# A change to a kernel

A Trainium2 kernel in raw Bass. Each change is traced through the code before it is run; then its result is given, and at the end why.

## The kernel

This version passes the check below. Parts that the changes do not touch are left out, as marked.

~~~python
from contextlib import ExitStack
import concourse.bass as bass
from concourse import mybir
ALU = mybir.AluOpType
ACT = mybir.ActivationFunctionType
F32 = mybir.dt.float32
F16 = mybir.dt.float16
I32 = mybir.dt.int32
P = 128
SLOPE = 0.2
EPS = 1e-5
MASKED = -1.0e30
WS = 256.0
TS = 16.0
BF16 = mybir.dt.bfloat16
AX_X = mybir.AxisListType.X
ds = bass.ds
class Apart:
    def __init__(self, phase):
        self.held, self.phase = {}, phase
    def __call__(self, eng):
        if eng not in self.held:
            self.held[eng] = eng.alloc_register(f"{self.phase}_held")
            eng.reg_mov(self.held[eng], 1)
        eng.reg_alu(self.held[eng], self.held[eng], 1, ALU.max)
    def end(self, eng, passed):
        if eng in self.held:
            eng.wait_ge(passed, self.held[eng])
def attention_phase(nc, k, x, adj, w_src, w_dst, attn_b, gate_w, gate_b):
    B, N, H = x.shape
    E = gate_w.shape[1]
    TPB = N // P
    NT = B * TPB
    HT = TPB // 2
    KT = H // P
    resid, ident, ident16, ones = k.resid, k.ident, k.ident16, k.ones
    ctx = ExitStack()
    with ctx:
        def sb(name, shape, dt=F32):
            return ctx.enter_context(nc.sbuf_tensor(name, shape, dt))
        def ps(name, shape, dt=F32):
            return ctx.enter_context(nc.psum_tensor(name, shape, dt))
        def sem(name):
            return ctx.enter_context(nc.semaphore(name))
# ... lines 45 to 50 left out
        gate_raw = sb("gate_raw", [P, KT, E])
        gate_parts = sb("gate_parts", [P, 2, KT, E], F16)
# ... lines 53 to 59 stand in the diff
        dots_junk = sb("dots_junk", [P, 4, H], mybir.dt.bfloat16)
        diag = sb("diag", [P, 4, P])
# ... lines 62 to 82 left out
        x_in = sem("x_in")
# ... lines 84 to 112 left out
        rstd2_ready = sem("rstd2_ready")
        ln2_ready = sem("ln2_ready")
# ... lines 115 to 122 stand in the diff
        gate_ready = sem("gate_ready")
        logits_ready = sem("logits_ready")
        LAST_LAG = 16
        PEELED = 2
        apart = Apart("attention")
        def phase1(eng, step, last=1):
# ... lines 129 to 142 left out
        block = ctx.enter_context(nc.Block())
        @block.sync
        def _(sp):
# ... lines 146 to 151 left out
            def step(b, t, valid, more):
                if t < TPB:
                    load(b, t, more)
                g, j = tile_of(b, t, 15)
                if valid(g):
                    sp.wait_ge(lo_ready, g + 1)
                    sp.dma_start(k.token_x[ds(g, 1)].rearrange("t p c -> p (t c)"), parts[:, j % 4, :]
# ... lines 159 to 169 stand in the diff
                if t == 1 and more >= 2:
                    sp.wait_ge(x_in, (b + 2) * 16)
                    sp.dma_start(resid[:, ds((b + 2) * TPB, TPB), :],
                                 x[ds(b + 2, 1)].rearrange("b (t p) h -> p (b t) h", p=P)).then_inc(x_in, 16)
                if not (isinstance(b, int) and b == 0):
                    sp.wait_ge(score_ready, (b - 1) * TPB + (t + 1))
                sp.dma_start(pen[:, t, :].bitcast(I32),
# ... lines 177 to 183 stand in the diff
        def _(pool):
# ... lines 185 to 191 stand in the diff
            pool.wait_ge(consts_ready, 3)
            nc.gpsimd.tensor_copy(ident16[:, :], ident[:, :]).then_inc(consts_ready, 1)
# ... lines 194 to 489 left out
def expert_phases(nc, k, sw1, sb1, sw2, sb2, sact, ew1, eb1, ew2, eb2, eact, out):
    E, H, I2 = ew1.shape
    I = I2 // 2
    KT = H // P
    IT = 2
    IP = I // IT
    B, N, _ = out.shape
    TPB = N // P
    NT = B * TPB
    ST = k.expert_x.shape[0] // P
# ... lines 500 to 505 stand in the diff
    with ctx:
        def sb(name, shape, dt=F32):
            return ctx.enter_context(nc.sbuf_tensor(name, shape, dt))
        def sem(name):
# ... lines 510 to 517 stand in the diff
            def rsb(name, shape, dt=F32):
                return rctx.enter_context(nc.sbuf_tensor(name, shape, dt))
            def rsem(name):
                return rctx.enter_context(nc.semaphore(name))
# ... lines 522 to 530 left out
            place = rsb("place", [P, E, NT])
            big = rsb("big", [P, ST, E])
            best = [rsb(f"best{i}", [P, NT]) for i in range(2)]
            pick = [rsb(f"pick{i}", [P, NT]) for i in range(2)]
# ... lines 535 to 543 stand in the diff
            upper_ready = rsem("upper_ready")
            counted = rsem("counted")
            prefixed = rsem("prefixed")
            gap_ready = rsem("gap_ready")
            odds_ready = rsem("odds_ready")
            soft_in = rsem("soft_in")
# ... lines 550 to 561 stand in the diff
                               allow_small_or_imprecise_dtypes=True).then_inc(made, 1)
# ... lines 563 to 568 stand in the diff
            @block.tensor
            def _(pe):
                pe.wait_ge(upper_ready, 1)
# ... lines 572 to 585 stand in the diff
                def link(ins):
                    count[0] += 1
                    ins.then_inc(chain, 1)
                    dve.wait_ge(chain, count[0])
                def over_tiles(a):
# ... lines 591 to 597 stand in the diff
                    link(nc.vector.tensor_tensor(hit[:, :, :], source[:, :, :], over_experts(best[i][:, :]), ALU.is_equal))
                    link(nc.vector.tensor_tensor(hit[:, :, :], hit[:, :, :], over_tiles(eid[:, :]), ALU.mult))
# ... lines 600 to 632 left out
                for i in range(2):
                    link(nc.vector.tensor_tensor(hit[:, :, :], chosen[i][:, :, :], place[:, :, :].rearrange("p e t -> p t e"),
# ... lines 635 to 669 stand in the diff
        sig = wsb("sig", [P, U, I])
# ... lines 671 to 677 stand in the diff
                    step(q, u, lambda n: n >= 0)
            with eng.Fori(PEELED, tiles // U) as q:
                for u in range(U):
                    step(q, u, lambda n: True)
            for u in range(U, U + lag):
                step(tiles // U - 1, u, lambda n: n < tiles)
        def since(n, before):
            return not isinstance(n, int) or n >= before
        class Signals:
            def __init__(self, name, enter):
                self.xT_raw = enter(nc.semaphore(name + "xT_raw"))
                self.xT_ready = enter(nc.semaphore(name + "xT_ready"))
                self.up_done = enter(nc.semaphore(name + "up_done"))
                self.gated_ready = enter(nc.semaphore(name + "gated_ready"))
                self.up_ready = enter(nc.semaphore(name + "up_ready"))
                self.sig_ready = enter(nc.semaphore(name + "sig_ready"))
                self.prod_ready = enter(nc.semaphore(name + "prod_ready"))
                self.hid_ready = enter(nc.semaphore(name + "hid_ready"))
                self.hidT_raw = enter(nc.semaphore(name + "hidT_raw"))
                self.hidT_high = enter(nc.semaphore(name + "hidT_high"))
# ... lines 698 to 724 stand in the diff
                        if since(n, 2):
                            pe.wait_ge(s.hidT_ready, n - 1)
# ... lines 727 to 744 stand in the diff
                        if since(n, 2):
                            pe.wait_ge(s.xT_ready, n - 1)
# ... lines 747 to 752 stand in the diff
                    n, b, v = at(q, u, 7)
                    if valid(n):
# ... lines 755 to 759 left out
                    if valid(n):
                        act.wait_ge(s.xT_raw, n + 1)
                        if since(n, U):
                            act.wait_ge(s.up_done, n - (U - 1))
# ... lines 764 to 770 stand in the diff
                        nc.scalar.activation(sig[:, v, :], gated[:, v, :], ACT.Sigmoid,
                                             scale=par[:, 5, ds(e, 1)]).then_inc(s.sig_ready, 1)
# ... lines 773 to 778 left out
                run_tiles(act, tiles, step, LAST)
            def vector_step(dve):
# ... lines 781 to 787 stand in the diff
                            dve.wait_ge(s.hid_ready, n - (U - 1))
                        nc.vector.tensor_scalar(gated[:, v, :], ps_h[b][:, 0:I], par[:, 2, ds(e, 1)], par[:, 0, ds(e, 1)],
# ... lines 790 to 798 left out
                    if valid(n):
                        dve.wait_ge(s.gated_ready, n + 1)
                        dve.wait_ge(s.up_ready, n + 1)
                        nc.vector.scalar_tensor_tensor(out=up[:, v, :], in0=up[:, v, :], scalar=par[:, 4, ds(e, 1)],
                                                       in1=gated[:, v, :], op0=ALU.add, op1=ALU.mult
# ... lines 804 to 810 stand in the diff
                            dve.wait_ge(s.hidT_raw, m - (U - 1))
# ... lines 812 to 827 left out
        with sctx:
            def ssem(name):
                return sctx.enter_context(nc.semaphore(name))
# ... lines 831 to 834 left out
            psums = psum_banks(sctx, "s_")
            s = Signals("s_", sctx.enter_context)
# ... lines 837 to 842 stand in the diff
            w1_high = ssem("w1_high")
            w1_ready = ssem("w1_ready")
            w2_high = ssem("w2_high")
# ... lines 846 to 851 left out
            def split(eng, e, nth):
# ... lines 853 to 860 left out
                else:
                    eng.wait_ge(w1_high, nth + 1)
                    for c in range(KT):
                        nc.vector.scalar_tensor_tensor(
                            out=w1[:, ds(e, 1), c, 1, :].rearrange("p e (two i) -> p (e two) i", two=2), in0=paired[:, c, :, :],
                            scalar=WS, in1=w1[:, ds(e, 1), c, 0, :].rearrange("p e (two i) -> p (e two) i", two=2),
                            op0=ALU.mult, op1=ALU.subtract).then_inc(w1_ready, 1)
                    eng.wait_ge(w2_high, nth + 1)
                    nc.vector.scalar_tensor_tensor(
# ... lines 870 to 876 stand in the diff
                eng.wait_ge(x_in[u], (q + 1) * 16)
            def add_shared(dve, s, q, u, n, bank):
                nc.vector.scalar_tensor_tensor(out=resid[:, ds(n, 1), :].rearrange("p t h -> p (t h)"), in0=bank[:, :],
# ... lines 880 to 886 stand in the diff
            def _(sp):
# ... lines 888 to 907 left out
                def step(q, u, valid):
                    n = q * U + u
                    if u == 0 and since(n, U):
                        sp.reg_alu(done, done, 32, ALU.add)
# ... lines 912 to 918 stand in the diff
                run_tiles(sp, NT, step, 0)
            @block.gpsimd
            def _(pool):
# ... lines 922 to 940 stand in the diff
            @block.tensor
            def _(pe):
                pe.wait_ge(two_ready, 2)
                pe.wait_ge(w1_ready, KT)
                pe.wait_ge(w2_ready, 1)
                pe.wait_ge(bias_ready, 32)
                tensor_run(pe)
            @block.scalar
            def _(act):
                act.wait_ge(bias_in, 64)
                nc.scalar.activation(bias_parts[:, 0, 0:I2].rearrange("p (two i) -> p two i", two=2),
                                     bias_raw[:, 0:I2].rearrange("p (i two) -> p two i", two=2), ACT.Copy,
                                     scale=WS).then_inc(bias_high, 1)
                nc.scalar.activation(bias_parts[:, 0, I2:I2 + H], bias_raw[:, I2:I2 + H], ACT.Copy,
                                     scale=YS).then_inc(bias_high, 1)
                split(nc.scalar, E, 0)
                scalar_run(act)
            @block.vector
            def _(dve):
                dve.wait_ge(bias_high, 2)
                nc.vector.scalar_tensor_tensor(out=bias_parts[:, 1, 0:I2].rearrange("p (two i) -> p two i", two=2),
                                               in0=bias_raw[:, 0:I2].rearrange("p (i two) -> p two i", two=2), scalar=WS,
                                               in1=bias_parts[:, 0, 0:I2].rearrange("p (two i) -> p two i", two=2),
                                               op0=ALU.mult, op1=ALU.subtract).then_inc(bias_low, 1)
                nc.vector.scalar_tensor_tensor(out=bias_parts[:, 1, I2:I2 + H], in0=bias_raw[:, I2:I2 + H], scalar=YS,
                                               in1=bias_parts[:, 0, I2:I2 + H],
                                               op0=ALU.mult, op1=ALU.subtract).then_inc(bias_low, 1)
                split(nc.vector, E, 0)
                vector_run(dve)
# ... lines 970 to 1004 stand in the diff
            @block.scalar
            def _(act):
                scalar_run(act)
            @block.vector
            def _(dve):
                vector_run(dve)
# ... lines 1011 to 1066 stand in the diff
                   ew1, eb1, ew2, eb2, eact, out):
    B, N, H = x.shape
    E, _, I2 = ew1.shape
    NT = B * N // P
    K = 2
# ... lines 1072 to 1079 stand in the diff
        k.ident = ctx.enter_context(nc.sbuf_tensor("ident", [P, P], F32))
        k.ident16 = ctx.enter_context(nc.sbuf_tensor("ident16", [P, P], F16))
        k.ones = ctx.enter_context(nc.sbuf_tensor("ones", [P, P], F32))
# ... lines 1083 to 1103 left out
~~~

## The check

Each version is built for the chip and then run in the instruction-level simulator with its race detector on. The run must end, and the outputs must be finite and agree with the reference within bounds. A version can fail by a data race, a semaphore race, a deadlock, NaN or inf, wrong values, a read of memory that it has not written, or a refusal by the build. The simulator fills memory that was never written with NaN and refuses most reads of bytes that still belong to an earlier tile. The race detector takes semaphore waits and drains, with what follows from them, as order. Queue order serves between TensorE's matmuls and transposes, except in the row-tile case below; on another engine it does not order a compute instruction's write after an earlier compute instruction's read, whatever the distance. It also counts as data races, when nothing orders them, two engines on one PSUM bank and 32-partition quadrant, reads included; two matmuls from different row tiles of one tiling mode into one bank and quadrant; and two Pool instructions in which different Q7 cores both read or both write the same 16 partitions, the cores being counted from each operand's start partition. A wait on an engine's compute instruction covers its earlier compute instructions. Most reads of SBUF or PSUM bytes last written under another tensor's name are refused, padding included.

## Change 1, to the kernel above

~~~diff
--- before.py
+++ after.py
@@ -53,7 +53,7 @@
         gate_row = sb("gate_row", [P, E])
         parts = sb("parts", [P, 4, 2 * H], F16)
         xT = sb("xT", [P, 2, 2 * KT, P], F16)
-        zeros = sb("zeros", [P, 2 * H], F16)
+        blank = sb("blank", [P, k.row], F16)
         w_rows = sb("w_rows", [P, 2, H])
         b_col = sb("b_col", [P, 1])
         b8_col = sb("b8_col", [P, 1])
@@ -115,8 +115,8 @@
         hi_ready = sem("hi_ready")
         lo_ready = sem("lo_ready")
         parts_out = [sem(f"parts_out{i}") for i in range(4)]
-        zeros_ready = sem("zeros_ready")
-        zeros_stored = sem("zeros_stored")
+        blank_ready = sem("blank_ready")
+        blanks_stored = sem("blanks_stored")
         gate_parts_ready = sem("gate_parts_ready")
         xT_raw = sem("xT_raw")
         xT_ready = sem("xT_ready")
@@ -159,11 +159,11 @@
                                  ).then_inc(parts_out[j % 4], 16)
             def load(b, t, more):
                 if t == 4:
-                    sp.wait_ge(zeros_ready, 1)
+                    sp.wait_ge(blank_ready, 4)
                     rows = k.expert_x.rearrange("(b t p) c -> b p t c", b=B, p=P)
                     sp.dma_start(rows[ds(b, 1)].rearrange("b p t c -> p (b t) c"),
-                                 zeros[:, :].rearrange("p (a c) -> p a c", a=1).broadcast_to([P, rows.shape[2], 2 * H])
-                                 ).then_inc(zeros_stored, 16)
+                                 blank[:, :].rearrange("p (a c) -> p a c", a=1).broadcast_to([P, rows.shape[2], k.row])
+                                 ).then_inc(blanks_stored, 16)
                 if t == 0 and isinstance(b, int) and b == 0:
                     sp.wait_ge(x_in, 16)
                     sp.dma_start(resid[:, TPB:2 * TPB, :], x[1].rearrange("(t p) h -> p t h", p=P)).then_inc(x_in, 16)
@@ -177,7 +177,7 @@
                              adj[ds(b, 1), t * P:(t + 1) * P, :].rearrange("b p n -> p (b n)")
                              ).then_inc(adj_in[t], 16)
             phase1(sp, step, last=2)
-            sp.wait_ge(zeros_stored, 16 * B)
+            sp.wait_ge(blanks_stored, 16 * B)
             for i in range(4):
                 sp.wait_ge(parts_out[i], 16 * NT // 4)
         @block.gpsimd
@@ -185,7 +185,12 @@
             nc.gpsimd.memset(ident[:, :], 0.0).then_inc(ident_zeroed, 1)
             nc.gpsimd.memset(ones[:, :], 1.0).then_inc(consts_ready, 1)
             nc.gpsimd.memset(mhalf[:, :], -0.5).then_inc(consts_ready, 1)
-            nc.gpsimd.memset(zeros[:, :], 0.0).then_inc(zeros_ready, 1)
+            nc.gpsimd.memset(blank[:, 0:2 * H], 0.0).then_inc(blank_ready, 1)
+            nc.gpsimd.memset(blank[:, 2 * H:2 * H + 1], float(NT)).then_inc(blank_ready, 1)
+            nc.gpsimd.iota(blank[:, 2 * H + 1:2 * H + 2], [[0, 1]], base=0, channel_multiplier=2,
+                           allow_small_or_imprecise_dtypes=True).then_inc(blank_ready, 1)
+            nc.gpsimd.memset(blank[:, 2 * H + 2:2 * H + 4], -1.0).then_inc(blank_ready, 1)
+            pool.wait_ge(blank_ready, 4)
             pool.wait_ge(ident_zeroed, 1)
             nc.gpsimd.affine_select(out=ident[:, :], in_=ident[:, :], compare_op=ALU.not_equal, fill=1.0,
                                     base=0, pattern=[[-1, P]], channel_multiplier=1).then_inc(consts_ready, 1)
@@ -500,6 +505,7 @@
     U = 4
     resid, ident, ident16, ones, logits = k.resid, k.ident, k.ident16, k.ones, k.logits
     YS = WS * TS
+    UP_LAG, DOWN_LAG = 2, 8
     LAST = 9
     PEELED = -(-(LAST + 1) // U)
     ctx = ExitStack()
@@ -510,8 +516,10 @@
             return ctx.enter_context(nc.semaphore(name))
         slot = sb("slot", [P, 2, NT], I32)
         share = sb("share", [P, 2, NT])
-        tile_expert = sb("tile_expert", [P, ST], I32)
-        par = sb("par", [P, 7, E + 1])
+        GROUPS = ST // U + PEELED
+        words = sb("words", [P, 2, GROUPS], I32)
+        par = sb("par", [P, 8, ST + 1])
+        note = sb("note", [P, NT, 4], F16)
         routed = sem("routed")
         rctx = ExitStack()
         with rctx:
@@ -535,9 +543,17 @@
             slot_f = rsb("slot_f", [P, 2, NT])
             small = rsb("small", [P, 12, E])
             tile_f = rsb("tile_f", [P, ST])
+            lead = DOWN_LAG
+            tile_expert = rsb("tile_expert", [P, GROUPS * U + lead])
+            words_f = rsb("words_f", [P, 2, GROUPS])
             gap = rsb("gap", [P, NT])
-            act_raw = rsb("act_raw", [P, E + 1, 5])
-            soft = rsb("soft", [P, 6, 2, E + 1])
+            act_raw = rsb("act_raw", [E + 1, 5])
+            soft = rsb("soft", [E + 1, 6, 2])
+            scalars = rsb("scalars", [E + 1, 8])
+            own_no = rsb("own_no", [E + 1, 1])
+            own_tile = rsb("own_tile", [E + 1, ST + 1])
+            spread = rsb("spread", [E + 1, 8, P])
+            ps_par = [rctx.enter_context(nc.psum_tensor(f"ps_par{i}", [P, 2, 256], F32)) for i in range(4)]
             ps_count = rctx.enter_context(nc.psum_tensor("ps_count", [P, 2, E], F32))
             loaded = rsem("loaded")
             made = rsem("made")
@@ -550,12 +566,13 @@
             soft_exp = rsem("soft_exp")
             soft_ln = rsem("soft_ln")
             chain = rsem("chain")
+            spread_ready = rsem("spread_ready")
+            par_spread = rsem("par_spread")
             block = rctx.enter_context(nc.Block())
             @block.sync
             def _(sp):
-                sp.dma_start(act_raw[:, 0:E, :].rearrange("p e c -> p (e c)"),
-                             eact.rearrange("(a e) c -> a (e c)", a=1).broadcast_to([P, E * 5])).then_inc(loaded, 16)
-                sp.dma_start(act_raw[:, E, :], sact.rearrange("(a c) -> a c", a=1).broadcast_to([P, 5])).then_inc(loaded, 16)
+                sp.dma_start(act_raw[0:E, :], eact).then_inc(loaded, 16)
+                sp.dma_start(act_raw[E:E + 1, :], sact.rearrange("(a c) -> a c", a=1)).then_inc(loaded, 16)
             @block.gpsimd
             def _(pool):
                 nc.gpsimd.iota(eid[:, :], [[1, E]], base=-E, channel_multiplier=0,
@@ -563,6 +580,12 @@
                 nc.gpsimd.iota(steps_row[:, :], [[P, NB]], base=0, channel_multiplier=0,
                                allow_small_or_imprecise_dtypes=True).then_inc(made, 1)
                 nc.gpsimd.iota(tiles_row[:, :], [[1, ST]], base=0, channel_multiplier=0,
+                               allow_small_or_imprecise_dtypes=True).then_inc(made, 1)
+                nc.gpsimd.iota(note[:, :, 0], [[1, NT]], base=0, channel_multiplier=0,
+                               allow_small_or_imprecise_dtypes=True).then_inc(made, 1)
+                nc.gpsimd.iota(note[:, :, 1], [[0, NT]], base=0, channel_multiplier=2,
+                               allow_small_or_imprecise_dtypes=True).then_inc(made, 1)
+                nc.gpsimd.iota(own_no[:, :], [[0, 1]], base=0, channel_multiplier=1,
                                allow_small_or_imprecise_dtypes=True).then_inc(made, 1)
                 nc.gpsimd.affine_select(out=upper[:, :], in_=ones[:, :], compare_op=ALU.is_gt, fill=0.0,
                                         base=0, pattern=[[1, P]], channel_multiplier=-1).then_inc(upper_ready, 1)
@@ -572,14 +595,18 @@
                 pe.wait_ge(counted, 1)
                 nc.tensor.matmul(ps_count[:, 0, :], upper[:, :], small[:, 0, :], start=True, stop=True)
                 nc.tensor.matmul(ps_count[:, 1, :], ones[:, :], small[:, 0, :], start=True, stop=True).then_inc(prefixed, 1)
+                pe.wait_ge(spread_ready, 1)
+                for c in range(8):
+                    nc.tensor.matmul(ps_par[c // 2][:, c % 2, 0:ST + 1], spread[:, c, :], own_tile[:, :],
+                                     start=True, stop=True).then_inc(par_spread, 1)
             @block.scalar
             def _(act):
                 act.wait_ge(gap_ready, 1)
                 nc.scalar.activation(gap[:, :], gap[:, :], ACT.Exp).then_inc(odds_ready, 1)
                 act.wait_ge(soft_in, 1)
-                nc.scalar.activation(soft[:, 2, :, :], soft[:, 1, :, :], ACT.Exp).then_inc(soft_exp, 1)
+                nc.scalar.activation(soft[:, 2, :], soft[:, 1, :], ACT.Exp).then_inc(soft_exp, 1)
                 act.wait_ge(soft_exp, 1)
-                nc.scalar.activation(soft[:, 3, :, :], soft[:, 2, :, :], ACT.Ln, bias=ones[:, 0:1]).then_inc(soft_ln, 1)
+                nc.scalar.activation(soft[:, 3, :], soft[:, 2, :], ACT.Ln, bias=ones[0:E + 1, 0:1]).then_inc(soft_ln, 1)
             @block.vector
             def _(dve):
                 count = [0]
@@ -591,7 +618,15 @@
                     return a.rearrange("p (a e) -> p a e", a=1).broadcast_to([P, NT, E])
                 def over_experts(a):
                     return a.rearrange("p (t a) -> p t a", a=1).broadcast_to([P, NT, E])
-                dve.wait_ge(made, 3)
+                dve.wait_ge(loaded, 32)
+                link(nc.vector.tensor_scalar(soft[:, 0, :], act_raw[:, 3:5], -1.0, None, ALU.mult))
+                nc.vector.tensor_tensor(soft[:, 1, :], act_raw[:, 3:5], soft[:, 0, :], ALU.min).then_inc(soft_in, 1)
+                link(nc.vector.tensor_scalar(soft[:, 4, :], act_raw[:, 3:5], 0.0, None, ALU.max))
+                link(nc.vector.tensor_scalar(scalars[:, 4:5], act_raw[:, 2:3], WS, None, ALU.mult))
+                link(nc.vector.tensor_scalar(scalars[:, 5:6], act_raw[:, 0:1], 1.0 / WS, None, ALU.mult))
+                link(nc.vector.tensor_scalar(scalars[:, 6:7], act_raw[:, 1:2], TS / (WS * WS), None, ALU.mult))
+                dve.wait_ge(made, 6)
+                link(nc.vector.tensor_copy(scalars[:, 7:8], own_no[:, :]))
                 source = logits
                 for i in range(2):
                     link(nc.vector.tensor_reduce(best[i][:, :], source[:, :, :], AX_X, ALU.max))
@@ -635,35 +670,51 @@
                                                  ALU.mult))
                     link(nc.vector.tensor_reduce(slot_f[:, i, :], hit[:, :, :], AX_X, ALU.add))
                 nc.vector.tensor_copy(slot[:, :, :], slot_f[:, :, :]).then_inc(routed, 1)
+                for c in (2, 3):
+                    nc.vector.tensor_scalar(note[:, :, c], pick[1][:, :], float(E), None, ALU.add).then_inc(routed, 1)
                 link(nc.vector.tensor_tensor(big[:, :, :], small[:, 5, :].rearrange("p (a e) -> p a e", a=1).broadcast_to([P, ST, E]),
                                              tiles_row[:, :].rearrange("p (n a) -> p n a", a=1).broadcast_to([P, ST, E]),
                                              ALU.is_le))
                 link(nc.vector.tensor_reduce(tile_f[:, :], big[:, :, :], AX_X, ALU.add))
-                nc.vector.tensor_scalar(tile_expert[:, :], tile_f[:, :], float(E - 1), None, ALU.min).then_inc(routed, 1)
+                link(nc.vector.memset(tile_expert[:, :], 0.0))
+                link(nc.vector.tensor_scalar(tile_expert[:, lead:lead + ST], tile_f[:, :], float(E - 1), None, ALU.min))
+                for i, first in enumerate((lead - UP_LAG, lead - DOWN_LAG)):
+                    def member(j):
+                        return tile_expert[:, first + j:first + j + (GROUPS - 1) * U + 1:U]
+                    link(nc.vector.scalar_tensor_tensor(out=words_f[:, i, :], in0=member(3), scalar=16.0, in1=member(2),
+                                                        op0=ALU.mult, op1=ALU.add))
+                    link(nc.vector.scalar_tensor_tensor(out=words_f[:, i, :], in0=words_f[:, i, :], scalar=16.0,
+                                                        in1=member(1), op0=ALU.mult, op1=ALU.add))
+                    link(nc.vector.scalar_tensor_tensor(out=words_f[:, i, :], in0=words_f[:, i, :], scalar=16.0,
+                                                        in1=member(0), op0=ALU.mult, op1=ALU.add))
+                nc.vector.tensor_copy(words[:, :, :], words_f[:, :, :]).then_inc(routed, 1)
                 dve.wait_ge(odds_ready, 1)
                 link(nc.vector.tensor_scalar(best[0][:, :], gap[:, :], 1.0, None, ALU.add))
                 link(nc.vector.reciprocal(share[:, 0, :], best[0][:, :]))
                 nc.vector.tensor_tensor(share[:, 1, :], gap[:, :], share[:, 0, :], ALU.mult).then_inc(routed, 1)
-                dve.wait_ge(loaded, 32)
-                raw = act_raw[:, :, :].rearrange("p e c -> p c e")
-                link(nc.vector.tensor_scalar(soft[:, 0, :, :], raw[:, 3:5, :], -1.0, None, ALU.mult))
-                nc.vector.tensor_tensor(soft[:, 1, :, :], raw[:, 3:5, :], soft[:, 0, :, :], ALU.min).then_inc(soft_in, 1)
-                link(nc.vector.tensor_scalar(soft[:, 4, :, :], raw[:, 3:5, :], 0.0, None, ALU.max))
+                link(nc.vector.tensor_scalar(own_tile[:, 0:ST], tile_expert[0:E + 1, lead:lead + ST], own_no[:, :], None, ALU.is_equal))
+                link(nc.vector.tensor_scalar(own_tile[:, ST:ST + 1], own_no[:, :], float(E), None, ALU.is_equal))
                 dve.wait_ge(soft_ln, 1)
-                link(nc.vector.tensor_tensor(soft[:, 5, :, :], soft[:, 3, :, :], soft[:, 4, :, :], ALU.add))
-                nc.vector.tensor_scalar(par[:, 0:2, :], soft[:, 5, :, :], WS, None, ALU.mult).then_inc(routed, 1)
-                nc.vector.tensor_scalar(par[:, 2:4, :], soft[:, 5, :, :], -WS, None, ALU.mult).then_inc(routed, 1)
-                nc.vector.tensor_scalar(par[:, 4, :], raw[:, 2, :], WS, None, ALU.mult).then_inc(routed, 1)
-                nc.vector.tensor_scalar(par[:, 5, :], raw[:, 0, :], 1.0 / WS, None, ALU.mult).then_inc(routed, 1)
-                nc.vector.tensor_scalar(par[:, 6, :], raw[:, 1, :], TS / (WS * WS), None, ALU.mult).then_inc(routed, 1)
-        idx = sb("idx", [P, U, 2], I32)
+                link(nc.vector.tensor_tensor(soft[:, 5, :], soft[:, 3, :], soft[:, 4, :], ALU.add))
+                link(nc.vector.tensor_scalar(scalars[:, 0:2], soft[:, 5, :], WS, None, ALU.mult))
+                link(nc.vector.tensor_scalar(scalars[:, 2:4], soft[:, 5, :], -WS, None, ALU.mult))
+                for c in range(8):
+                    ins = nc.vector.tensor_scalar(spread[:, c, :], ones[0:E + 1, :], scalars[:, c:c + 1], None, ALU.mult)
+                    if c < 7:
+                        link(ins)
+                ins.then_inc(spread_ready, 1)
+                for c in range(8):
+                    dve.wait_ge(par_spread, c + 1 if c % 2 else c + 2)
+                    nc.vector.tensor_copy(par[:, c, :], ps_par[c // 2][:, c % 2, 0:ST + 1]).then_inc(routed, 1)
+        idx = sb("idx", [P, 2, U, 2], I32)
+        dest = sb("dest", [P, U], I32)
         wctx = ctx.enter_context(ExitStack())
         def wsb(name, shape, dt=F32):
             return wctx.enter_context(nc.sbuf_tensor(name, shape, dt))
         w1 = wsb("w1", [P, E + 1, KT, 2, I2], F16)
         w2 = wsb("w2", [IP + 2, E + 1, IT, 2, H], F16)
         b1 = wsb("b1", [2, E + 1, I2], F16)
-        xrow = wsb("xrow", [P, U, 2 * H], F16)
+        xrow = wsb("xrow", [P, U, k.row], F16)
         xT = wsb("rows_T", [P, U, 2 * KT, P], F16)
         gated = wsb("gated", [P, U, I])
         up = wsb("up", [P, U, I])
@@ -671,7 +722,6 @@
         hid = wsb("hid", [P, U, I])
         hidT = wsb("hidT", [IP + 2, U, 2, IT, P], F16)
         two16 = wsb("two16", [2, P], F16)
-        y = wsb("y", [P, U, H])
         def run_tiles(eng, tiles, step, lag):
             for q in range(PEELED):
                 for u in range(U):
@@ -698,27 +748,15 @@
                 self.hidT_ready = enter(nc.semaphore(name + "hidT_ready"))
                 self.down_done = enter(nc.semaphore(name + "down_done"))
                 self.y_taken = enter(nc.semaphore(name + "y_taken"))
-        def feed_forward(s, psums, tiles, expert_of, x_wait, x_slot_free, take_y, y_engine, prepare):
+        def feed_forward(s, psums, tiles, experts_of, par_at, x_wait, take_y, y_engine, prepare):
             ps_xT, ps_h, ps_hT, ps_y = psums
             terms = [(c, xp, wp) for xp, wp in ((0, 0), (0, 1), (1, 0)) for c in range(KT)]
             hid_terms = [(c, xp, wp) for xp, wp in ((0, 0), (0, 1), (1, 0)) for c in range(IT)]
             def at(q, u, lag):
                 return q * U + (u - lag), (u - lag) % 2, (u - lag) % U
             def tensor_step(pe):
+                group = [None]
                 def step(q, u, valid):
-                    n, b, v = at(q, u, 2)
-                    if valid(n):
-                        e = expert_of(pe, n)
-                        pe.wait_ge(s.xT_ready, n + 1)
-                        if since(n, 2):
-                            pe.wait_ge(s.up_ready, n - 1)
-                        nc.tensor.matmul(ps_h[b][:, :], two16[:, :], b1[:, ds(e, 1), :].rearrange("p e i -> p (e i)"),
-                                         start=True, stop=False)
-                        for i, (c, xp, wp) in enumerate(terms):
-                            ins = nc.tensor.matmul(ps_h[b][:, :], xT[:, v, xp * KT + c, :],
-                                                   w1[:, ds(e, 1), c, wp, :].rearrange("p e i -> p (e i)"),
-                                                   start=False, stop=(i == len(terms) - 1))
-                        ins.then_inc(s.up_done, 1)
                     n, b, v = at(q, u, 6)
                     if valid(n):
                         pe.wait_ge(s.hid_ready, n + 1)
@@ -727,18 +765,9 @@
                         for c in range(IT):
                             ins = nc.tensor.transpose(ps_hT[b][:, c, :], hid[:, v, c * IP:(c + 1) * IP], ident[:, :])
                         ins.then_inc(s.hidT_raw, 1)
-                    n, b, v = at(q, u, 8)
-                    if valid(n):
-                        e = expert_of(pe, n)
-                        pe.wait_ge(s.hidT_ready, n + 1)
-                        if since(n, 2):
-                            pe.wait_ge(s.y_taken, n - 1)
-                        for i, (c, xp, wp) in enumerate(hid_terms):
-                            rows = IP + 2 if i == 0 else IP
-                            ins = nc.tensor.matmul(ps_y[b][:, :], hidT[0:rows, v, xp, c, :],
-                                                   w2[0:rows, ds(e, 1), c, wp, :].rearrange("p e h -> p (e h)"),
-                                                   start=(i == 0), stop=(i == len(hid_terms) - 1))
-                        ins.then_inc(s.down_done, 1)
+                    if u % U == 0:
+                        group[0] = experts_of(pe, q + u // U)
+                    e_up, e_down = group[0](u % U)
                     n, b, v = at(q, u, 0)
                     if u < U:
                         x_wait(pe, q, u, n)
@@ -747,6 +776,29 @@
                         for c in range(2 * KT):
                             ins = nc.tensor.transpose(ps_xT[b][:, c, :], xrow[:, u, c * P:(c + 1) * P], ident16[:, :])
                         ins.then_inc(s.xT_raw, 1)
+                    n, b, v = at(q, u, UP_LAG)
+                    if valid(n):
+                        pe.wait_ge(s.xT_ready, n + 1)
+                        if since(n, 2):
+                            pe.wait_ge(s.up_ready, n - 1)
+                        nc.tensor.matmul(ps_h[b][:, :], two16[:, :], b1[:, ds(e_up, 1), :].rearrange("p e i -> p (e i)"),
+                                         start=True, stop=False)
+                        for i, (c, xp, wp) in enumerate(terms):
+                            ins = nc.tensor.matmul(ps_h[b][:, :], xT[:, v, xp * KT + c, :],
+                                                   w1[:, ds(e_up, 1), c, wp, :].rearrange("p e i -> p (e i)"),
+                                                   start=False, stop=(i == len(terms) - 1))
+                        ins.then_inc(s.up_done, 1)
+                    n, b, v = at(q, u, DOWN_LAG)
+                    if valid(n):
+                        pe.wait_ge(s.hidT_ready, n + 1)
+                        if since(n, 2):
+                            pe.wait_ge(s.y_taken, n - 1)
+                        for i, (c, xp, wp) in enumerate(hid_terms):
+                            rows = IP + 2 if i == 0 else IP
+                            ins = nc.tensor.matmul(ps_y[b][:, :], hidT[0:rows, v, xp, c, :],
+                                                   w2[0:rows, ds(e_down, 1), c, wp, :].rearrange("p e h -> p (e h)"),
+                                                   start=(i == 0), stop=(i == len(hid_terms) - 1))
+                        ins.then_inc(s.down_done, 1)
                 run_tiles(pe, tiles, step, LAST)
             def scalar_step(act):
                 def step(q, u, valid):
@@ -764,7 +816,7 @@
                         nc.scalar.activation(xT[:, v, :, :], ps_xT[b][:, :, :], ACT.Copy).then_inc(s.xT_ready, 1)
                     n, b, v = at(q, u, 4)
                     if valid(n):
-                        e = expert_of(act, n)
+                        e = par_at(n)
                         act.wait_ge(s.gated_ready, n + 1)
                         if since(n, U):
                             act.wait_ge(s.hid_ready, n - (U - 1))
@@ -781,7 +833,7 @@
                 def step(q, u, valid):
                     n, b, v = at(q, u, 3)
                     if valid(n):
-                        e = expert_of(dve, n)
+                        e = par_at(n)
                         dve.wait_ge(s.up_done, n + 1)
                         if since(n, U):
                             dve.wait_ge(s.sig_ready, n - (U - 1))
@@ -804,7 +856,7 @@
                                                        ).then_inc(s.prod_ready, 1)
                     m, b, v = at(q, u, 5)
                     if valid(m):
-                        e = expert_of(dve, m)
+                        e = par_at(m)
                         dve.wait_ge(s.prod_ready, m + 1)
                         dve.wait_ge(s.sig_ready, m + 1)
                         if since(m, U):
@@ -837,6 +889,7 @@
             x_in = [ssem(f"rows_in{i}") for i in range(U)]
             scattered = [ssem(f"scattered{i}") for i in range(U)]
             idx_ready = ssem("idx_ready")
+            noted = ssem("noted")
             two_ready = ssem("two_ready")
             raw1_in = ssem("raw1_in")
             raw2_in = ssem("raw2_in")
@@ -870,7 +923,13 @@
                         out=w2[0:IP, ds(e, 1), :, 1, :].rearrange("p e c h -> p (e c) h"), in0=raw2[:, :, :], scalar=WS,
                         in1=w2[0:IP, ds(e, 1), :, 0, :].rearrange("p e c h -> p (e c) h"),
                         op0=ALU.mult, op1=ALU.subtract).then_inc(w2_ready, 1)
-            def split_in_loop(eng, q, u):
+            def note_and_split(eng, q, u):
+                if eng is nc.scalar and u < U:
+                    n = q * U + u
+                    if since(n, U):
+                        eng.wait_ge(scattered[u], q * 32)
+                    nc.scalar.activation(xrow[:, u, 2 * H:2 * H + 4],
+                                         note[:, ds(n, 1), :].rearrange("p n c -> p (n c)"), ACT.Copy).then_inc(noted, 1)
                 if u == U - 1:
                     split(eng, q, q + 1)
             def shared_x_wait(eng, q, u, n):
@@ -880,7 +939,7 @@
                                                scalar=1.0 / YS, in1=resid[:, ds(n, 1), :].rearrange("p t h -> p (t h)"),
                                                op0=ALU.mult, op1=ALU.add).then_inc(s.y_taken, 1)
             tensor_run, scalar_run, vector_run = feed_forward(
-                s, psums, NT, lambda eng, n: E, shared_x_wait, None, add_shared, "vector", split_in_loop)
+                s, psums, NT, lambda pe, q: lambda u: (E, E), lambda n: ST, shared_x_wait, add_shared, "vector", note_and_split)
             apart = Apart("scatter")
             block = sctx.enter_context(nc.Block())
             @block.sync
@@ -912,7 +971,7 @@
                     if since(n, U):
                         sp.wait_ge(s.xT_raw, n - (U - 1))
                         sp.wait_ge(scattered[u], done)
-                    sp.dma_start(xrow[:, u, :], k.token_x[ds(n, 1)].rearrange("t p c -> p (t c)")).then_inc(x_in[u], 16)
+                    sp.dma_start(xrow[:, u, 0:2 * H], k.token_x[ds(n, 1)].rearrange("t p c -> p (t c)")).then_inc(x_in[u], 16)
                     if u == U - 1:
                         load_raw(ew1[ds(q, 1)].rearrange("e (k p) i -> p (e k) i", p=P),
                                  ew2[ds(q, 1)].rearrange("e (c p) h -> p (e c) h", p=IP), q + 1)
@@ -922,19 +981,28 @@
                 nc.gpsimd.memset(two16[:, :], 1.0).then_inc(two_ready, 1)
                 nc.gpsimd.memset(hidT[IP:IP + 2, :, 0, 0, :], 1.0).then_inc(two_ready, 1)
                 pool.wait_ge(two_ready, 2)
-                def step(q, u, valid):
-                    n = q * U + u
-                    if since(n, U):
-                        pool.wait_ge(scattered[u], q * 32)
-                    nc.gpsimd.tensor_copy(idx[:, u, :], slot[:, :, ds(n, 1)].rearrange("p c n -> p (c n)")).then_inc(idx_ready, 1)
-                    pool.wait_ge(x_in[u], (q + 1) * 16)
-                    pool.wait_ge(idx_ready, n + 1)
+                def scatter(r, h):
+                    first = isinstance(r, int) and r == 0
+                    if not first:
+                        for u in range(U):
+                            pool.wait_ge(scattered[u], (2 * r + (h - 1)) * 32)
                     apart(pool)
-                    for i in range(2):
-                        nc.gpsimd.indirect_dma_start(
-                            out=k.expert_x[:, :], out_offset=bass.IndirectOffsetOnAxis(ap=idx[:, u, i:i + 1], axis=0),
-                            in_=xrow[:, u, :], in_offset=None).then_inc(scattered[u], 16)
-                run_tiles(pool, NT, step, 0)
+                    nc.gpsimd.tensor_copy(idx[:, h, :, :].rearrange("p u c -> p c u"),
+                                          slot[:, :, ds(r * 2 * U + h * U, U)]).then_inc(idx_ready, 1)
+                    pool.wait_ge(idx_ready, 2 * r + (h + 1))
+                    for u in range(U):
+                        pool.wait_ge(x_in[u], (2 * r + (h + 1)) * 16)
+                        pool.wait_ge(noted, r * 2 * U + (h * U + u + 1))
+                        apart(pool)
+                        for i in range(2):
+                            nc.gpsimd.indirect_dma_start(
+                                out=k.expert_x[:, :], out_offset=bass.IndirectOffsetOnAxis(ap=idx[:, h, u, i:i + 1], axis=0),
+                                in_=xrow[:, u, :], in_offset=None).then_inc(scattered[u], 16)
+                scatter(0, 0)
+                scatter(0, 1)
+                with pool.Fori(1, NT // (2 * U)) as r:
+                    scatter(r, 0)
+                    scatter(r, 1)
                 apart.end(pool, idx_ready)
                 for u in range(U):
                     pool.wait_ge(scattered[u], NT // U * 32)
@@ -970,35 +1038,70 @@
         ectx = ExitStack()
         with ectx:
             psums = psum_banks(ectx, "e_")
+            y = ectx.enter_context(nc.sbuf_tensor("y", [P, U, H], F32))
+            dest_f = ectx.enter_context(nc.sbuf_tensor("dest_f", [P, ST], F32))
+            noted = ectx.enter_context(nc.semaphore("e_noted"))
+            within = ectx.enter_context(nc.sbuf_tensor("within", [P, 2], F32))
+            within_ready = ectx.enter_context(nc.semaphore("within_ready"))
+            dest_ready = ectx.enter_context(nc.semaphore("dest_ready"))
             s = Signals("e_", ectx.enter_context)
             x_in = [ectx.enter_context(nc.semaphore(f"e_rows_in{i}")) for i in range(U)]
             y_out = [ectx.enter_context(nc.semaphore(f"e_y_out{i}")) for i in range(U)]
-            def routed_expert(eng, n):
-                return eng.value_load(tile_expert[0:1, ds(n, 1)], min_val=0, max_val=E - 1)
+            def routed_experts(pe, q):
+                up_word, down_word = [pe.value_load(words[0:1, i, ds(q, 1)], min_val=0, max_val=16 ** U - 1)
+                                      for i in range(2)]
+                return lambda u: ((up_word >> 4 * u) & (E - 1), (down_word >> 4 * u) & (E - 1))
             def expert_x_wait(eng, q, u, n):
                 eng.wait_ge(x_in[u], (q + 1) * 16)
             def store_y(act, s, q, u, n, bank):
                 if since(n, U):
                     act.wait_ge(y_out[u % U], (q + u // U) * 16)
                 nc.scalar.activation(y[:, u % U, :], bank[:, :], ACT.Copy, scale=1.0 / YS).then_inc(s.y_taken, 1)
+            def place_rows(eng, q, u):
+                if eng is nc.vector and u < U:
+                    tail = xrow[:, u, 2 * H:2 * H + 4]
+                    n = q * U + u
+                    eng.wait_ge(x_in[u], (q + 1) * 16)
+                    if since(n, 2):
+                        eng.wait_ge(noted, n - 1)
+                    nc.vector.scalar_tensor_tensor(out=within[:, u % 2:u % 2 + 1], in0=tail[:, 2:3], scalar=par[:, 7, ds(n, 1)],
+                                                   in1=tail[:, 1:2], op0=ALU.is_equal, op1=ALU.add).then_inc(within_ready, 1)
+                    eng.wait_ge(within_ready, n + 1)
+                    nc.vector.scalar_tensor_tensor(out=dest_f[:, ds(n, 1)], in0=tail[:, 0:1], scalar=2.0 * P,
+                                                   in1=within[:, u % 2:u % 2 + 1], op0=ALU.mult, op1=ALU.add).then_inc(noted, 1)
             tensor_run, scalar_run, vector_run = feed_forward(
-                s, psums, ST, routed_expert, expert_x_wait, None, store_y, "scalar", None)
+                s, psums, ST, routed_experts, lambda n: n, expert_x_wait, store_y, "scalar", place_rows)
+            apart = Apart("place")
             block = ectx.enter_context(nc.Block())
             @block.sync
             def _(sp):
                 def step(q, u, valid):
                     n = q * U + u
-                    if u < U:
+                    if since(n, U):
+                        sp.wait_ge(s.xT_raw, n - (U - 1))
+                        sp.wait_ge(noted, n - (U - 1))
+                    sp.dma_start(xrow[:, u, :], k.expert_x[ds(n * P, P), :]).then_inc(x_in[u], 16)
+                run_tiles(sp, ST, step, 0)
+            @block.gpsimd
+            def _(pool):
+                def step(q, u, valid):
+                    n, v = q * U + (u - LAST), (u - LAST) % U
+                    if valid(n):
                         if since(n, U):
-                            sp.wait_ge(s.xT_raw, n - (U - 1))
-                        sp.dma_start(xrow[:, u, :], k.expert_x[ds(n * P, P), :]).then_inc(x_in[u], 16)
-                    n = q * U + (u - LAST)
-                    if valid(n):
-                        sp.wait_ge(s.y_taken, n + 1)
-                        sp.dma_start(k.expert_y[ds(n * P, P), :], y[:, (u - LAST) % U, :]).then_inc(y_out[(u - LAST) % U], 16)
-                run_tiles(sp, ST, step, LAST)
+                            pool.wait_ge(y_out[v], (q + (u - LAST) // U) * 16)
+                        pool.wait_ge(noted, n + 1)
+                        apart(pool)
+                        nc.gpsimd.tensor_copy(dest[:, v:v + 1], dest_f[:, ds(n, 1)]).then_inc(dest_ready, 1)
+                        pool.wait_ge(dest_ready, n + 1)
+                        pool.wait_ge(s.y_taken, n + 1)
+                        apart(pool)
+                        nc.gpsimd.indirect_dma_start(
+                            out=k.choice_y[:, :], out_offset=bass.IndirectOffsetOnAxis(ap=dest[:, v:v + 1], axis=0),
+                            in_=y[:, v, :], in_offset=None).then_inc(y_out[v], 16)
+                run_tiles(pool, ST, step, LAST)
+                apart.end(pool, dest_ready)
                 for u in range(U):
-                    sp.wait_ge(y_out[u], ST // U * 16)
+                    pool.wait_ge(y_out[u], ST // U * 16)
             @block.tensor
             def _(pe):
                 tensor_run(pe)
@@ -1011,56 +1114,55 @@
         wctx.close()
         cctx = ExitStack()
         with cctx:
-            choice = [cctx.enter_context(nc.sbuf_tensor(f"choice{i}", [P, U, H], F32)) for i in range(2)]
-            total = cctx.enter_context(nc.sbuf_tensor("total", [P, U, H], F32))
-            idx_copied = cctx.enter_context(nc.semaphore("idx_copied"))
-            gathered = [cctx.enter_context(nc.semaphore(f"gathered{i}")) for i in range(U)]
+            CU, CB = 2, 4
+            STEPS = NT // CU
+            choice = cctx.enter_context(nc.sbuf_tensor("choice", [P, CB, CU, 2, H], F32))
+            chosen_in = [cctx.enter_context(nc.semaphore(f"chosen_in{i}")) for i in range(CB)]
             half_added = cctx.enter_context(nc.semaphore("half_added"))
             both_added = cctx.enter_context(nc.semaphore("both_added"))
-            stored = [cctx.enter_context(nc.semaphore(f"stored{i}")) for i in range(U)]
-            out_tiles = out.rearrange("b (t p) h -> (b t) p h", p=P)
-            apart = Apart("gather")
+            stored = cctx.enter_context(nc.semaphore("stored"))
+            out_tiles = out.rearrange("b (t p) h -> p (b t) h", p=P)
+            choice_rows = k.choice_y[0:2 * NT * P, :].rearrange("(t p c) h -> p t c h", p=P, c=2)
             block = cctx.enter_context(nc.Block())
-            @block.gpsimd
-            def _(pool):
-                def step(q, u, valid):
-                    n = q * U + u
-                    if since(n, U):
-                        pool.wait_ge(gathered[u], q * 32)
-                    nc.gpsimd.tensor_copy(idx[:, u, :], slot[:, :, ds(n, 1)].rearrange("p c n -> p (c n)")).then_inc(idx_copied, 1)
-                    pool.wait_ge(idx_copied, n + 1)
-                    if since(n, U):
-                        pool.wait_ge(both_added, n - (U - 1))
-                    apart(pool)
-                    for i in range(2):
-                        nc.gpsimd.indirect_dma_start(
-                            out=choice[i][:, u, :], out_offset=None, in_=k.expert_y[:, :],
-                            in_offset=bass.IndirectOffsetOnAxis(ap=idx[:, u, i:i + 1], axis=0)).then_inc(gathered[u], 16)
-                run_tiles(pool, NT, step, 0)
-                apart.end(pool, idx_copied)
+            def run_steps(eng, step):
+                for v in range(CB):
+                    step(0, v)
+                with eng.Fori(1, STEPS // CB) as r:
+                    for v in range(CB):
+                        step(r, v)
+            @block.sync
+            def _(sp):
+                def step(r, v):
+                    m = r * CB + v
+                    if not (isinstance(r, int) and r == 0):
+                        sp.wait_ge(both_added, (m - (CB - 1)) * CU)
+                    sp.dma_start(choice[:, v, :, :, :].rearrange("p t c h -> p t (c h)"),
+                                 choice_rows[:, ds(m * CU, CU), :, :].rearrange("p t c h -> p t (c h)")
+                                 ).then_inc(chosen_in[v], 16)
+                run_steps(sp, step)
             @block.vector
             def _(dve):
-                def step(q, u, valid):
-                    n = q * U + u
-                    dve.wait_ge(gathered[u], (q + 1) * 32)
-                    if since(n, U):
-                        dve.wait_ge(stored[u], q * 16)
-                    nc.vector.scalar_tensor_tensor(out=total[:, u, :], in0=choice[0][:, u, :], scalar=share[:, 0, ds(n, 1)],
-                                                   in1=resid[:, ds(n, 1), :].rearrange("p t h -> p (t h)"),
-                                                   op0=ALU.mult, op1=ALU.add).then_inc(half_added, 1)
-                    dve.wait_ge(half_added, n + 1)
-                    nc.vector.scalar_tensor_tensor(out=total[:, u, :], in0=choice[1][:, u, :], scalar=share[:, 1, ds(n, 1)],
-                                                   in1=total[:, u, :], op0=ALU.mult, op1=ALU.add).then_inc(both_added, 1)
-                run_tiles(dve, NT, step, 0)
-            @block.sync
-            def _(sp):
-                def step(q, u, valid):
-                    n = q * U + u
-                    sp.wait_ge(both_added, n + 1)
-                    sp.dma_start(out_tiles[ds(n, 1)].rearrange("t p h -> p (t h)"), total[:, u, :]).then_inc(stored[u], 16)
-                run_tiles(sp, NT, step, 0)
-                for u in range(U):
-                    sp.wait_ge(stored[u], NT // U * 16)
+                def step(r, v):
+                    m = r * CB + v
+                    dve.wait_ge(chosen_in[v], (r + 1) * 16)
+                    for i in range(2):
+                        for c in range(CU):
+                            n = m * CU + c
+                            if i == 1:
+                                dve.wait_ge(half_added, n + 1)
+                            tile = resid[:, ds(n, 1), :].rearrange("p t h -> p (t h)")
+                            nc.vector.scalar_tensor_tensor(
+                                out=tile, in0=choice[:, v, c, i, :], scalar=share[:, i, ds(n, 1)], in1=tile,
+                                op0=ALU.mult, op1=ALU.add).then_inc((half_added, both_added)[i], 1)
+                run_steps(dve, step)
+            @block.scalar
+            def _(act):
+                def step(r, v):
+                    m = r * CB + v
+                    act.wait_ge(both_added, (m + 1) * CU)
+                    act.dma_start(out_tiles[:, ds(m * CU, CU), :], resid[:, ds(m * CU, CU), :]).then_inc(stored, 16)
+                run_steps(act, step)
+                act.wait_ge(stored, STEPS * 16)
 class Kept:
     pass
 def gnn_moe_kernel(nc, x, adj, w_src, w_dst, attn_b, gate_w, gate_b, sw1, sb1, sw2, sb2, sact,
@@ -1072,8 +1174,9 @@
     ST = NT * K + E
     k = Kept()
     k.token_x = nc.dram_tensor("token_x", (NT, P, 2 * H), F16, kind="Internal").ap()
-    k.expert_x = nc.dram_tensor("expert_x", (ST * P, 2 * H), F16, kind="Internal").ap()
-    k.expert_y = nc.dram_tensor("expert_y", (ST * P, H), F32, kind="Internal").ap()
+    k.row = 2 * H + 4
+    k.expert_x = nc.dram_tensor("expert_x", (ST * P, k.row), F16, kind="Internal").ap()
+    k.choice_y = nc.dram_tensor("choice_y", (NT * P * K + 2 * P, H), F32, kind="Internal").ap()
     k.bias_rows = nc.dram_tensor("bias_rows", (2, E + 1, I2 + H), F16, kind="Internal").ap()
     with ExitStack() as ctx:
         k.resid = ctx.enter_context(nc.sbuf_tensor("resid", [P, NT, H], F32))
~~~

### Trace

1. Hunks in order. Attention: `zeros` becomes `blank` [P, k.row], with semaphores `blank_ready` and `blanks_stored`. Routing: `words`, a wider `par`, `note`, `own_no`, `own_tile`, `spread`, `ps_par` (4 banks), and a new `made` count. `idx` is doubled, `dest` added, `xrow` widened, `y` moved. `feed_forward`: PE order, `experts_of`, `par_at`. Shared phase: `noted`, and `scatter` by halves. Expert phase: `place_rows` and a Pool scatter into `choice_y`. Combine: `choice`, `chosen_in`, in-place `resid`, stores from ScalarE. DRAM: `expert_x` rows gain four values and `choice_y` replaces `expert_y`.

2. Is `blank` complete before its DMA? The writes cover columns 0:2H, 2H, 2H+1 and 2H+2:2H+4, each adding one; `sp.wait_ge(blank_ready, 4)` covers all. The columns are disjoint. In fp16, NT, 2p up to 254 and -1 are exact. Row (b t p) receives partition p's tail, so a blank row at place p in its tile carries 2p.

3. `made`: three old iotas plus `note` 0, `note` 1 and `own_no` give 6, matching `dve.wait_ge(made, 6)`. `act_raw` takes two DMAs and the wait is 32, their full total. The softplus chain: `soft_in` follows the linked `soft[:, 0]`; Exp and Ln are separated by `soft_exp`. ScalarE first waits for `gap_ready`, while DVE reaches `soft_ln` only after the gap work, so there is no cycle.

4. PE and DVE on `ps_par`: bank c//2 holds c even and odd. DVE waits for `c + 1 if c % 2 else c + 2`: c=0 waits 2, c=1 waits 2, c=6 waits 8. Both matmuls of a bank are finished before either read, so no bank is shared in time. `spread` entries 0..6 are linked and 7 increments `spread_ready`; `own_tile` is linked earlier. The product is sum over e of scalars[e,c]·(expert of tile == e), and column ST selects row E. Each group is one `start=True` matmul, closed before the next in that bank. Operands start at partition 0 on E+1 rows, and the fp32 output stays in PSUM, which TensorE may write and VectorE may read.

5. Are the packed words aligned? `lead` = 8. Word 0 starts at 6: nibble u of group g is index 6+4g+u, tile 4g+u-2. Word 1 starts at 0: tile 4g+u-8. The highest index is 6+3+4(GROUPS-1) = 4·GROUPS+5, inside 4·GROUPS+8. PEELED is 3; the tail runs u=4..12 on q=ST/U-1 and loads groups ST/U, ST/U+1 and ST/U+2, the last being GROUPS-1. Padding is memset to 0. Values up to 65535 are exact in fp32. The mask `E - 1` needs E to be a power of two, and the factor 16.0 needs E to be at most 16; the shape itself is left out.

6. PE reorder: at step s it does the hidden transpose s-6, the input transpose s, up s-2, down s-8. Up s-2 needs `xT_ready` from ScalarE at its step s-1, whose sigmoid needs `gated` s-5, whose `up_done` came at PE step s-3. All of these lie earlier, so no loop forms.

7. Shared phase, slot u=0. ScalarE writes the tail of `xrow`, waiting on `scattered[u]` at q·32; the DMA writes 0:2H, disjoint. Pool issues after `x_in[u]` and `noted` n+1. Could `scattered` at (2r+h-1)·32 be met by mixed increments, since group q-1 is already in flight? Group q-1's load had waited for `done` = (q-1)·32, so all of group q-2 finished before q-1 was issued. Middle trip r=1, h=0: q=2, wait 32, idx half 0 last used by q=0. Final total NT/U·32 matches. The wait before rewriting `idx` therefore covers every reader.

8. Expert placement. `within` = (e2 == expert of tile) + 2p; `dest_f` = 256n + within, matching "(t p c)". `pick` is e-E because `eid` has base -E, so adding E restores e2. Choice 0's expert differs from e2, giving c=0. At n=2 the slot of n=0 is overwritten: the wait `noted` 1 covers its reader. `within_ready` n+1 covers the read. SP reload of `xrow` waits for `xT_raw` and `noted` at n-3, covering both readers of tile n-4.

9. Pool at lag 9: u=0, q=3 gives n=3, v=3, count q+(-9//4)=0; n=7 waits 16. `dest` and `y` are then free; `dest_ready` and `y_taken` n+1 cover the producers. One DMA per slot is in flight, so the count has no mixed increments. Final ST/U·16 matches.

10. Do two placements collide? Real rows have unique targets. Blank rows all go to 256·NT+2p. Inside one DMA these differ by p, so the Trainium skill's warning about repeated indices does not apply. Across neighbouring DMAs of trailing empty tiles, however, the same spare rows are written, and only the DMA four tiles back has been waited for. Those rows are never read (`k.choice_y[0:2 * NT * P, :]`), so no value is affected. Whether the detector resolves indirect destinations by row is not shown; a whole-tensor view would already object to the unordered pair of scatters into `expert_x`. This stays an open risk.

11. Combine: slot v, m=4 waits `both_added` ≥ 2, tiles 0 and 1, exactly the former occupants. `half_added` n+1 orders the second in-place add. ScalarE stores after (m+1)·2, and no one writes those `resid` tiles later. `chosen_in[v]` has one DMA in flight. The final `stored` is STEPS·16. Every choice row is written, two per token.

12. Space: `par` grows by a few KiB, while `y` leaves the span that holds raw weights. The total cannot be formed from printed shapes. The Block boundaries, used unchanged, order `par`, `words` and `note` for later phases.

13. Weighing: all counts, indices and slots agree. The riskiest new access is the `choice_y` scatter; real rows are closed by their unique 256n+2p+c index, and the spare-row overlap is harmless to values but could be reported as a race. The forecast is a pass, with that race as the main alternative.

Verdict before the run: it passes the check (chance of passing: 72 in 100).

### Result

The version failed with a data race.

~~~text
RaceCondition: Single-core race (core 0)
WRITE(choice_y) without proper synchronization with prior op WRITE(choice_y) that updates e_y_out3 to 336, but this WRITE only waited on e_y_out3 >= 320. Both are SDMA packets (numbered per (queue, engine) ring, over the whole run, in the order their producers registered them): prior is packet #211 on SWDGE queue 0 (qPoolDynamic) engine 8; current is packet #213 on SWDGE queue 0 (qPoolDynamic) engine 8: same ring (engine 8), but no packet from #211 up to (not including) #213 carries DMB or WB, and a bit on the later packet itself orders nothing before it. Remedy: DMB or WB on the earlier packe [cut]
Prior Instruction I-6255 :  PL DMACopy out=[dt.float32@choice_y_set:[[256, 16640], [1, 256]]] in=[dt.float32@y_set+768:[[1024, 128], [1, 256]], dt.int32@dest_set+3:[[4, 128], [1, 1]], R[Pool_last_index_6253]] queue=qPoolDynamic mode=Copy oob_is_err=True cce_op=AluOpType.bypass single_packet=False ant_dge_precooked=False  update:S[e_y_out3]+=16
Current Instruction I-6291 :  PL DMACopy out=[dt.float32@choice_y_set:[[256, 16640], [1, 256]]] in=[dt.float32@y_set+256:[[1024, 128], [1, 256]], dt.int32@dest_set+1:[[4, 128], [1, 1]], R[Pool_last_index_6289]] queue=qPoolDynamic mode=Copy oob_is_err=True cce_op=AluOpType.bypass single_packet=False ant_dge_precooked=False  update:S[e_y_out1]+=16
~~~

## Trying a fix

Step 10 found it: `dest_set+3` and `dest_set+1` are two DMAs whose blank rows hit the same spare rows of `choice_y`. The second had only `e_y_out3` >= 320, not 336. The overlap also occurs away from trailing tiles. Each scatter must await its predecessor's full count.

~~~diff
--- before.py
+++ after.py
@@ -1095,4 +1095,6 @@
                         pool.wait_ge(dest_ready, n + 1)
                         pool.wait_ge(s.y_taken, n + 1)
+                        if since(n, 1):
+                            pool.wait_ge(y_out[(v - 1) % U], (q + (u - LAST + U - 1) // U) * 16)
                         apart(pool)
                         nc.gpsimd.indirect_dma_start(
~~~

Each scatter into `choice_y` now follows the whole of the one before, and by the chain all earlier ones. At q=3, u=0, tile 3 waits for slot 2 at 16; at u=1, tile 4 waits for slot 3 at 16. The next increment of each slot is issued after its wait, so no count mixes. The DMA waits on nothing later, so no cycle forms. The remaining risk is a hidden fault in the combine phase, which the first run may not have reached. Chance of passing: 85 in 100.

The patched version passed the check.

The patched version passed, so waiting for the preceding scatter's full count removes every report; it was not run on a chip. The patch cures the fault but adds more order than needed: at most one placement DMA is now in flight, and the `y_out[v]` wait is implied. "Each scatter must await its predecessor's full count" is too strong: distinct spare rows for unordered scatters would also do. No second place needs mending.

## Why change 1 failed

The deciding rule comes from the check and the settled order of a ring: a later packet's write is not ordered after an earlier packet's write, and overlapping DRAM writes count even if unread. The Trainium skill's DMA page also says that, within one queue of one SDMA engine, when a later descriptor completes, an earlier one is sure to have finished reading but not writing. Before the change, `k.expert_y[ds(n * P, P), :]` gave every tile its own rows. On a chip the overlap is real, but `k.choice_y[0:2 * NT * P, :]` never reads those rows, so the output is unharmed.

The trace in hindsight. Step 10 found the colliding rows and the missing wait, then set them aside: "Those rows are never read ... so no value is affected". Step 13 turned that into a pass. The check counts unordered writes to the same memory, read or not, so harmless values close nothing.

Step 10 also left open whether indirect targets are resolved by row. Printed code pointed to an answer: the replaced shared scatter in the passing kernel issued pairs into `expert_x` with only a per-slot wait, and passed. A whole-tensor view would have objected there, so resolution by row was the likely reading, and under it the equal targets 256·NT + 2p collide.

Step 10 further named only trailing empty tiles. Part-full last tiles of experts carry blanks too. The 21st increment of slot 3 belongs to n = 83; with one packet per DMA on the ring, the later write is n = 85, of 144 tiles if E is 16, the most that the word packing allows. The 16640 rows of `choice_y` give NT = 64, so at least 128 tiles hold real rows, and neither of the two is a trailing empty tile. The counts in step 9 stand.

To carry over. When padding rows of an indirect scatter get a dummy target, check whether DMAs in flight together share that target; rows nobody reads still count as a write-write race in this check.
